# A change to a kernel

A Trainium2 kernel in Tile for eight cores. Each change is traced through the code before it is run; then its result is given, and at the end why.

## The inputs

From the reference program:

~~~python
kernel_name = 'mk_adj_resnorm_d1_adj_r2_60206b'
_drawn_inputs = setup_float32
def setup_float32(seed: int=0):
    np.random.seed(seed)
    _w = jnp.asarray
    def _rec_inputs():
        import jax
        import jax.numpy as jnp
        _gk = jax.random.key(0)
        x = 7.22e-05 + 1 * jax.random.normal(jax.random.fold_in(_gk, 1), (128, 128, 256), jnp.float32)
        _a = jax.random.bernoulli(jax.random.fold_in(_gk, 2), 0.125, (128, 128, 128))
        _a = jnp.logical_or(_a, jnp.swapaxes(_a, -1, -2))
        _a = jnp.logical_or(_a, jnp.eye(128, dtype=bool))
        _af = _a.astype(jnp.float32)
        _af = _af * jax.random.uniform(jax.random.fold_in(_gk, 3), (128, 128, 128), jnp.float32, 0.05, 1)
        adj = _af
        return (x, adj)
    x, adj = _rec_inputs()
    def _L0_gnn_setup():
        import jax, jax.numpy as jnp
        import numpy as np
        EPS_LN = 1e-05
        def hypergraph_conv(x, adj, W, b):
            N, C, _ = adj.shape
            H = (adj != 0).astype(x.dtype)
            w = adj.reshape(N, -1)[:, :C]
            xw = jnp.einsum('ncd,hd->nch', x, W)
            Dn = jnp.einsum('nce,ne->nc', H, w)
            Dn = jnp.where(Dn > 0, 1.0 / Dn, 0.0)
            Be = H.sum(axis=1)
            Be = jnp.where(Be > 0, 1.0 / Be, 0.0)
            m = Be[:, :, None] * jnp.einsum('nce,nch->neh', H, xw)
            out = Dn[:, :, None] * jnp.einsum('nce,neh->nch', H, m)
            return out + b
        def layer_norm(x, g, b):
            mu = jnp.mean(x, axis=-1, keepdims=True)
            var = jnp.var(x, axis=-1, keepdims=True)
            return (x - mu) * jax.lax.rsqrt(var + EPS_LN) * g + b
        key = jax.random.key(0)
        ks = jax.random.split(key, 4)
        N, C, Din, Dh, Dout = (16, 512, 256, 512, 256)
        x = jax.random.normal(ks[0], (N, C, Din), dtype=jnp.float32)
        adj = jax.random.uniform(ks[1], (N, C, C), dtype=jnp.float32, minval=0.1, maxval=1.0)
        W1 = jax.random.normal(ks[2], (Dh, Din), dtype=jnp.float32) * (1.0 / np.sqrt(Din))
        b1 = jnp.zeros((Dh,), dtype=jnp.float32)
        gamma = jnp.ones((Dh,), dtype=jnp.float32)
        beta = jnp.zeros((Dh,), dtype=jnp.float32)
        W2 = jax.random.normal(ks[3], (Dout, Dh), dtype=jnp.float32) * (1.0 / np.sqrt(Dh))
        b2 = jnp.zeros((Dout,), dtype=jnp.float32)
        return {'x': x, 'adj': adj, 'W1': W1, 'b1': b1, 'gamma': gamma, 'beta': beta, 'W2': W2, 'b2': b2}
    _L0_gnn_all = _L0_gnn_setup()
    _L0_gnn_in = {k: v for k, v in _L0_gnn_all.items() if k in ('W1', 'b1', 'gamma', 'beta', 'W2', 'b2')}
    del _L0_gnn_all
    return {'x': x, 'adj': adj, 'L0_gnn_W1': _L0_gnn_in['W1'], 'L0_gnn_b1': _L0_gnn_in['b1'], 'L0_gnn_gamma': _L0_gnn_in['gamma'], 'L0_gnn_beta': _L0_gnn_in['beta'], 'L0_gnn_W2': _L0_gnn_in['W2'], 'L0_gnn_b2': _L0_gnn_in['b2']}
def setup_float32(seed=0):
    import zlib
    import numpy as np
    out = dict(_drawn_inputs(seed))
    spreads = {'L0_gnn_b1': (0.0, 0.1),
     'L0_gnn_gamma': (1.0, 0.2),
     'L0_gnn_beta': (0.0, 0.1),
     'L0_gnn_b2': (0.0, 0.545)}
    factors = {}
    for name, (base, spread) in spreads.items():
        noise = np.random.default_rng([zlib.crc32(name.encode()), seed]).standard_normal(out[name].shape)
        drawn = base * np.exp(spread * noise) if base else spread * noise
        out[name] = jnp.asarray(drawn.astype(out[name].dtype))
    for name, factor in factors.items():
        out[name] = (out[name] * factor).astype(out[name].dtype)
    return out
def setup_inputs():
    return {k: jnp.asarray(v).astype(jnp.bfloat16) for k, v in setup_float32(0).items()}
~~~

## The kernel

This version passes the check below. Lines that stand in the diff are not repeated here, as marked.

~~~python
from concourse import bass, mybir
from concourse.libnrt import ArmIdentity, get_dma_mask_from_physical
import contextlib
AF = mybir.ActivationFunctionType
ALU = mybir.AluOpType
BF = mybir.dt.bfloat16
F32 = mybir.dt.float32
ENG = mybir.EngineType
NCORE = 8
NG = 16
C = 128
D = 256
HID = 512
# ... lines 14 to 22 stand in the diff
    W1, b1 = ins["L0_gnn_W1"], ins["L0_gnn_b1"]
    gamma, beta = ins["L0_gnn_gamma"], ins["L0_gnn_beta"]
    W2, b2 = ins["L0_gnn_W2"], ins["L0_gnn_b2"]
    out = outs[0]
    is0 = nc.sync.partition_id() == 0
    with contextlib.ExitStack() as st:
# ... lines 29 to 38 stand in the diff
        prow = const.tile([12, 128], BF, name="prow")
        W1_sb = const.tile([128, 4, D], BF, name="W1_sb")
        W2_sb = const.tile([128, 2, HID], BF, name="W2_sb")
        b2row = const.tile([1, G, D], BF, name="b2row")
        def load(a, b):
            nc.sync.dma_start(out=adj_sb[:, a:b, :], in_=adj[a:b].rearrange("n c e -> c n e"))
            nc.sync.dma_start(out=x_sb[:, a:b, :], in_=x[a:b].rearrange("n c e -> c n e"))
        nc.scalar.dma_start(out=wrow[:], in_=adj[:, 0, :])
        nc.scalar.dma_start(out=prow[0:4, :], in_=gamma[:].rearrange("(b p) -> b p", p=128))
        nc.scalar.dma_start(out=prow[4:8, :], in_=beta[:].rearrange("(b p) -> b p", p=128))
        nc.scalar.dma_start(out=prow[8:12, :], in_=b1[:].rearrange("(b p) -> b p", p=128))
        for k in range(G):
            nc.scalar.dma_start(out=b2row[:, k, :], in_=b2[:].unsqueeze(0))
        load(0, 2)
        nc.sync.dma_start(out=W1_sb[:], in_=W1.rearrange("(b p) d -> p b d", p=128))
        load(2, 4)
        nc.sync.dma_start(out=W2_sb[:], in_=W2.rearrange("(b p) d -> p b d", p=128))
        load(4, 8)
        load(8, 16)
        ident = const.tile([128, 128], BF, name="ident")
        ident2 = const.tile([128, 128], BF, name="ident2")
        ones = const.tile([128, 128], BF, name="ones")
        twos = const.tile([128, 128], BF, name="twos")
        navg = const.tile([128, 128], BF, name="navg")
        epst = const.tile([128, 1], F32, name="epst")
        nc.vector.memset(epst[:], EPS)
        nc.vector.memset(ones[:], 1.0)
        nc.vector.memset(twos[:], 2.0)
        nc.vector.memset(navg[:], -1.0 / HID)
        warm = const.tile([128, 1], F32, name="warm")
        nc.scalar.activation(out=warm[:], in_=epst[:], func=AF.Sqrt)
        nc.gpsimd.affine_select(out=ident[:], in_=ones[:], compare_op=ALU.is_equal, fill=0.0,
# ... lines 71 to 79 stand in the diff
        W1T = const.tile([128, 2, HID], BF, name="W1T")
        W2T = const.tile([128, 4, D], BF, name="W2T")
        W2g = const.tile([128, 4, D], BF, name="W2g")
# ... lines 83 to 273 stand in the diff
        for k in range(256):
            a = ArmIdentity(k, n=256)
            _PHYS[(k // 128, int(a.logical) % 128)] = a
    return _PHYS[(node, logical % 128)]
def target(arm, r=0):
    lg = int(arm.logical)
    return _arm_of(int(arm) // 128, lg - lg % 8 + r)
def nmask(arm, r):
    src, dst = target(arm, r), target(arm, 0)
    return bin(get_dma_mask_from_physical(src.pa.phys, dst.pa.phys)).count("1")
~~~

## The check

Each version is built for the chip and then run in the instruction-level simulator with its race detector on. The run must end, and the outputs must be finite and agree with the reference within bounds. A version can fail by a data race, a semaphore race, a deadlock, NaN or inf, wrong values, a read of memory that it has not written, or a refusal by the build. The simulator fills memory that was never written with NaN and refuses most reads of bytes that still belong to an earlier tile. Tile gives a tile its slot at its first write; tiles of one tag take their slots in the order in which the code first writes them, while other ready work may be reordered; a deadlock over slots is found when the kernel is built.

## Change 1, to the kernel above

~~~diff
--- before.py
+++ after.py
@@ -14,9 +14,56 @@
 G = 2
 NGR = NG // G
 EPS = 1e-5
+PIECES = [(0, 1), (2, 3), (4, 5), (6,), (7,)]
 def input_shard_spec():
     axes = ("core_a", "core_b", "hbm")
     return {"x": (axes, None, None), "adj": (axes, None, None)}
+class Op:
+    def __init__(self, name, alts, deps, prio, opens=None, frees=None):
+        self.name, self.alts, self.deps, self.prio = name, alts, deps, prio
+        self.opens, self.frees = opens, frees
+        self.start = self.end = self.eng = None
+LAT = {"pe": 200, "act": 140, "dve": 130, "pool": 170, "load": 0}
+def plan(ops, banks, slack):
+    free = {"pe": 0, "act": 0, "dve": 0, "pool": 0, "load": 0}
+    slots = {k: [0] * n for k, n in banks.items()}
+    held = {}
+    left = list(ops)
+    order = []
+    while left:
+        cand = []
+        for op in left:
+            if any(d.end is None for d in op.deps):
+                continue
+            t = max([d.end + LAT[d.eng] if (d.eng, e0) != ("pe", "pe") else d.end
+                     for d in op.deps for e0 in [next(iter(op.alts))]] or [0])
+            if op.opens:
+                s = slots[op.opens[0]]
+                if not s:
+                    continue
+                t = max(t, min(s))
+            fins = {e: max(t, free[e]) + dur for e, (dur, _) in op.alts.items()}
+            e = min(fins, key=fins.get)
+            cand.append((max(t, free[e]), op.prio, e, op))
+        first = min(c[0] for c in cand)
+        best = None
+        for c in cand:
+            if c[0] <= first + slack and (best is None or c[1] < best[1]):
+                best = c
+        t, _, e, op = best
+        dur = op.alts[e][0]
+        op.eng, op.start, op.end = e, t, t + dur
+        free[e] = op.end
+        if op.opens:
+            s = slots[op.opens[0]]
+            s.remove(min(s))
+            held[op.opens[1]] = op.opens[0]
+        if op.frees:
+            slots[held.pop(op.frees)].append(op.end + LAT[e])
+        left.remove(op)
+        order.append(op)
+    order.sort(key=lambda o: o.start)
+    return order
 def kernel(tc, ins, outs):
     nc = tc.nc
     x, adj = ins["x"], ins["adj"]
@@ -29,10 +76,11 @@
         const = st.enter_context(tc.tile_pool(name="const", bufs=1))
         work = st.enter_context(tc.tile_pool(name="work", bufs=3))
         ps = st.enter_context(tc.tile_pool(name="ps", bufs=1, space=bass.MemoryType.PSUM))
-        recv = [const.tile([128, NCORE, G, D], BF, name=f"recv{g}") for g in range(NGR)]
+        recv = [const.tile([128, NCORE, G * len(p), D], BF, name=f"recv{k}") for k, p in enumerate(PIECES)]
+        osb = [const.tile([128, G * len(p), D], BF, name=f"osb{k}") for k, p in enumerate(PIECES)]
         cc = st.enter_context(tc.collective(
             replica_groups=[list(range(NCORE))],
-            shared_outs=[r[:] for r in recv], sems=NGR))
+            shared_outs=[r[:] for r in recv], sems=len(PIECES)))
         adj_sb = const.tile([128, NG, C], BF, name="adj_sb")
         x_sb = const.tile([128, NG, D], BF, name="x_sb")
         wrow = const.tile([NG, C], BF, name="wrow")
@@ -71,9 +119,7 @@
                                 base=0, pattern=[[-1, 128]], channel_multiplier=1)
         nc.gpsimd.affine_select(out=ident2[:], in_=twos[:], compare_op=ALU.is_equal, fill=0.0,
                                 base=0, pattern=[[-1, 128]], channel_multiplier=1)
-        BUFS = {"sa": 2, "pu": 3, "pz": 1, "py": 1, "pm": 1}
-        def bank(name):
-            return ps.tile([128, 512], F32, name=name, tag=name, bufs=BUFS[name])
+        BUFS = {"sa": 2, "pu": 2, "pz": 1, "py": 2, "pm": 1}
         pcol = const.tile([128, 12], F32, name="pcol")
         wcol = const.tile([128, NG], BF, name="wcol")
         gcol, becol, b1col = pcol[:, 0:4], pcol[:, 4:8], pcol[:, 8:12]
@@ -83,191 +129,340 @@
         W2c = const.tile([128, 4, D], BF, name="W2c")
         brep = const.tile([128, 4, 128], BF, name="brep")
         tbc = const.tile([128, D], F32, name="tbc")
-        def params():
-            pp = bank("pm")
-            nc.tensor.matmul(pp[:, 16:32], lhsT=wrow[:], rhs=ident[0:NG, 0:NG], start=True, stop=True)
-            nc.tensor.matmul(pp[:, 0:12], lhsT=prow[:], rhs=ident[0:12, 0:12], start=True, stop=True)
-            nc.vector.tensor_copy(out=wcol[:], in_=pp[:, 16:32])
-            nc.vector.tensor_copy(out=pcol[:], in_=pp[:, 0:12])
-        def weights1():
-            p = bank("pu")[:].bitcast(BF)
-            for db in range(2):
-                for hb in range(4):
-                    k = db * 4 + hb
-                    nc.tensor.transpose(p[:, k * 128:(k + 1) * 128],
-                                        W1_sb[:, hb, db * 128:(db + 1) * 128], ident[:])
-            nc.vector.tensor_copy(out=W1T[:].rearrange("p a b -> p (a b)"), in_=p)
-        def weights2():
-            p = bank("pz")[:].bitcast(BF)
-            for hb in range(4):
-                for ob in range(2):
-                    k = hb * 2 + ob
-                    nc.tensor.transpose(p[:, k * 128:(k + 1) * 128],
-                                        W2_sb[:, ob, hb * 128:(hb + 1) * 128], ident[:])
-            nc.vector.tensor_copy(out=W2T[:].rearrange("p a b -> p (a b)"), in_=p)
-            for hb in range(4):
-                nc.scalar.activation(out=W2g[:, hb, :], in_=p[:, hb * 256:(hb + 1) * 256], func=AF.Copy,
-                                     scale=gcol[:, hb:hb + 1])
-            nc.gpsimd.tensor_tensor(out=brep[:], in0=ones[:].unsqueeze(1).to_broadcast([128, 4, 128]),
-                                    in1=becol.unsqueeze(2).to_broadcast([128, 4, 128]), op=ALU.mult)
-            p = bank("py")
-            for hb in range(4):
-                nc.tensor.matmul(p[:, 0:256], lhsT=navg[:], rhs=W2g[:, hb, :], start=hb == 0, stop=hb == 3)
-            for hb in range(4):
-                nc.tensor.matmul(p[:, 256:512], lhsT=brep[:, hb, :], rhs=W2T[:, hb, :], start=hb == 0, stop=hb == 3)
-            nc.vector.tensor_tensor(out=W2c[:], in0=p[:, 0:256].unsqueeze(1).to_broadcast([128, 4, D]), in1=W2g[:], op=ALU.add)
-            nc.vector.tensor_copy(out=tbc[:], in_=p[:, 256:512])
         T = {}
+        ops = []
+        def bank(tag, key):
+            T[key] = ps.tile([128, 512], F32, name=tag, tag=tag, bufs=BUFS[tag])
+            return T[key]
+        def sb(name, g, shape, dt=BF, bufs=4):
+            T[name, g] = work.tile(shape, dt, name=name, bufs=bufs)
+            return T[name, g]
         def gc(t):
             return t.rearrange("p (a b) -> p a b", a=G)
-        def stage_a(g):
+        def add(name, alts, deps, prio, opens=None, frees=None):
+            op = Op(name, alts, [d for d in deps if d], prio, opens, frees)
+            ops.append(op)
+            return op
+        def mm(n, cols):
+            return n * (27 if cols < 32 else cols * PECOL)
+        nop = (lambda: None)
+        def load_at(t):
+            op = Op("load", {"load": (0, nop)}, [], -1)
+            op.eng, op.start, op.end = "load", t, t
+            return op
+        def params():
+            key = ("pp", 0)
+            def e1():
+                pp = bank("pm", key)
+                nc.tensor.matmul(pp[:, 16:32], lhsT=wrow[:], rhs=ident[0:NG, 0:NG], start=True, stop=True)
+                nc.tensor.matmul(pp[:, 0:12], lhsT=prow[:], rhs=ident[0:12, 0:12], start=True, stop=True)
+            def e2():
+                nc.vector.tensor_copy(out=wcol[:], in_=T[key][:, 16:32])
+                nc.vector.tensor_copy(out=pcol[:], in_=T[key][:, 0:12])
+            a = add("pp", {"pe": (60, e1)}, [load_at(11500)], -5, opens=("pm", key))
+            return add("pcol", {"dve": (160, e2)}, [a], -5, frees=key)
+        def weights1():
+            key = ("w1", 0)
+            def e1():
+                p = bank("pu", key)[:].bitcast(BF)
+                for db in range(2):
+                    for hb in range(4):
+                        k = db * 4 + hb
+                        nc.tensor.transpose(p[:, k * 128:(k + 1) * 128],
+                                            W1_sb[:, hb, db * 128:(db + 1) * 128], ident[:])
+            def e2():
+                nc.vector.tensor_copy(out=W1T[:].rearrange("p a b -> p (a b)"), in_=T[key][:].bitcast(BF))
+            a = add("w1t", {"pe": (860, e1)}, [load_at(13200)], 5, opens=("pu", key))
+            return add("W1T", {"dve": (600, e2)}, [a], 5, frees=key)
+        def weights2(pc):
+            k1, k2 = ("w2", 0), ("w2b", 0)
+            def e1():
+                p = bank("pz", k1)[:].bitcast(BF)
+                for hb in range(4):
+                    for ob in range(2):
+                        k = hb * 2 + ob
+                        nc.tensor.transpose(p[:, k * 128:(k + 1) * 128],
+                                            W2_sb[:, ob, hb * 128:(hb + 1) * 128], ident[:])
+            def e2():
+                nc.vector.tensor_copy(out=W2T[:].rearrange("p a b -> p (a b)"), in_=T[k1][:].bitcast(BF))
+            def e3():
+                for hb in range(4):
+                    nc.scalar.activation(out=W2g[:, hb, :], in_=T[k1][:].bitcast(BF)[:, hb * 256:(hb + 1) * 256],
+                                         func=AF.Copy, scale=gcol[:, hb:hb + 1])
+            def e4():
+                nc.gpsimd.tensor_tensor(out=brep[:], in0=ones[:].unsqueeze(1).to_broadcast([128, 4, 128]),
+                                        in1=becol.unsqueeze(2).to_broadcast([128, 4, 128]), op=ALU.mult)
+            def e5():
+                p = bank("py", k2)
+                for hb in range(4):
+                    nc.tensor.matmul(p[:, 0:256], lhsT=navg[:], rhs=W2g[:, hb, :], start=hb == 0, stop=hb == 3)
+                for hb in range(4):
+                    nc.tensor.matmul(p[:, 256:512], lhsT=brep[:, hb, :], rhs=W2T[:, hb, :],
+                                     start=hb == 0, stop=hb == 3)
+            def e6():
+                nc.vector.tensor_tensor(out=W2c[:], in0=T[k2][:, 0:256].unsqueeze(1).to_broadcast([128, 4, D]),
+                                        in1=W2g[:], op=ALU.add)
+            def e7():
+                nc.vector.tensor_copy(out=tbc[:], in_=T[k2][:, 256:512])
+            a = add("w2t", {"pe": (860, e1)}, [load_at(15300)], 6, opens=("pz", k1))
+            b = add("W2T", {"dve": (600, e2)}, [a], 6)
+            c = add("W2g", {"act": (1432, e3)}, [a, b, pc], 6, frees=k1)
+            d = add("brep", {"pool": (1050, e4)}, [pc], 6)
+            e = add("w2m", {"pe": (1700, e5)}, [b, c, d], 6, opens=("py", k2))
+            f = add("tbc", {"dve": (331, e7)}, [e], 6)
+            return f, add("W2c", {"dve": (1132, e6)}, [e, f], 6, frees=k2)
+        def stage_a(g, pc):
             o = g * G
             s = slice(o, o + G)
-            H = work.tile([128, G, C], BF, name="H")
-            nc.vector.tensor_scalar(out=H[:], in0=adj_sb[:, s, :], scalar1=0.0, scalar2=None, op0=ALU.not_equal)
-            sa = bank("sa")
-            sah = sa[:, 0:128].bitcast(BF)
-            for i in range(G):
-                nc.tensor.transpose(sah[:, i * 128:(i + 1) * 128], H[:, i, :], ident[:])
-            for i in range(G):
-                nc.tensor.matmul(sa[:, 128 + i:129 + i], lhsT=H[:, i, :], rhs=ones[:, 0:1], start=True, stop=True)
-            HT = work.tile([128, G, C], BF, name="HT")
-            nc.vector.tensor_copy(out=HT[:], in_=gc(sah))
-            for i in range(G):
-                nc.tensor.matmul(sa[:, 128 + G + i:129 + G + i], lhsT=HT[:, i, :], rhs=wcol[:, o + i:o + i + 1],
-                                 start=True, stop=True)
-            val = work.tile([128, 2 * G], F32, name="val")
-            nc.vector.tensor_copy(out=val[:], in_=sa[:, 128:128 + 2 * G])
-            safe = work.tile([128, 2 * G], F32, name="safe")
-            nc.vector.scalar_tensor_tensor(out=safe[:], in0=val[:], scalar=0.0, in1=val[:], op0=ALU.is_le, op1=ALU.max)
-            rec = work.tile([128, 2 * G], F32, name="rec")
-            nc.vector.reciprocal(out=rec[:], in_=safe[:])
-            bd = work.tile([128, 2 * G], F32, name="bd")
-            nc.vector.scalar_tensor_tensor(out=bd[:], in0=val[:], scalar=0.0, in1=rec[:], op0=ALU.is_gt, op1=ALU.mult)
-            dg = work.tile([128, G, C], BF, name="dg")
-            nc.gpsimd.tensor_tensor(out=dg[:], in0=ident[:].unsqueeze(1).to_broadcast([128, G, C]),
-                                    in1=bd[:, G:2 * G].unsqueeze(2).to_broadcast([128, G, C]), op=ALU.mult)
-            for i in range(G):
-                nc.tensor.matmul(sa[:, 256 + i * 128:256 + (i + 1) * 128], lhsT=H[:, i, :], rhs=dg[:, i, :],
-                                 start=True, stop=True)
-            HD = work.tile([128, G, C], BF, name="HD")
-            nc.vector.tensor_tensor(out=HD[:], in0=gc(sa[:, 256:512]),
-                                    in1=bd[:, 0:G].unsqueeze(2).to_broadcast([128, G, C]), op=ALU.mult)
-            for i in range(G):
-                nc.tensor.matmul(sa[:, i * 128:(i + 1) * 128], lhsT=HT[:, i, :], rhs=HD[:, i, :], start=True, stop=True)
-            AT = work.tile([128, G, C], BF, name="AT", bufs=4)
-            nc.scalar.copy(out=AT[:], in_=gc(sa[:, 0:256]))
-            px = bank("pu")
-            for db in range(2):
-                for i in range(G):
-                    k = db * G + i
-                    nc.tensor.matmul(px[:, k * 128:(k + 1) * 128], lhsT=x_sb[:, o + i, db * 128:(db + 1) * 128],
-                                     rhs=AT[:, i, :], start=True, stop=True)
-            AX = work.tile([128, 2, G * C], BF, name="AX")
-            nc.scalar.copy(out=AX[:], in_=px[:].rearrange("p (a b) -> p a b", a=2))
-            T[g] = dict(AX=AX, AT=AT)
-        def stage_b(g):
-            AX = T[g]["AX"]
-            R = work.tile([128, 4, G * C], BF, name="R")
-            S = work.tile([128, 4, G * C], BF, name="S")
+            P = PA + g * 10
+            k = ("sa", g)
+            pk = ("px", g)
+            def eH():
+                nc.vector.tensor_scalar(out=sb("H", g, [128, G, C])[:], in0=adj_sb[:, s, :], scalar1=0.0, scalar2=None,
+                                        op0=ALU.not_equal)
+            def eT():
+                sa, H = bank("sa", k), T["H", g]
+                sah = sa[:, 0:128].bitcast(BF)
+                for i in range(G):
+                    nc.tensor.transpose(sah[:, i * 128:(i + 1) * 128], H[:, i, :], ident[:])
+                for i in range(G):
+                    nc.tensor.matmul(sa[:, 128 + i:129 + i], lhsT=H[:, i, :], rhs=ones[:, 0:1], start=True, stop=True)
+            def eHT():
+                nc.vector.tensor_copy(out=sb("HT", g, [128, G, C])[:], in_=gc(T[k][:, 0:128].bitcast(BF)))
+            def eD():
+                for i in range(G):
+                    nc.tensor.matmul(T[k][:, 128 + G + i:129 + G + i], lhsT=T["HT", g][:, i, :],
+                                     rhs=wcol[:, o + i:o + i + 1], start=True, stop=True)
+            def eval_():
+                nc.vector.tensor_copy(out=sb("val", g, [128, 2 * G], F32)[:], in_=T[k][:, 128:128 + 2 * G])
+            def esafe():
+                val = T["val", g]
+                nc.vector.scalar_tensor_tensor(out=sb("safe", g, [128, 2 * G], F32)[:], in0=val[:], scalar=0.0,
+                                               in1=val[:], op0=ALU.is_le, op1=ALU.max)
+            def erec():
+                nc.vector.reciprocal(out=sb("rec", g, [128, 2 * G], F32)[:], in_=T["safe", g][:])
+            def ebd():
+                nc.vector.scalar_tensor_tensor(out=sb("bd", g, [128, 2 * G], F32)[:], in0=T["val", g][:], scalar=0.0,
+                                               in1=T["rec", g][:], op0=ALU.is_gt, op1=ALU.mult)
+            def edg():
+                nc.gpsimd.tensor_tensor(out=sb("dg", g, [128, G, C])[:],
+                                        in0=ident[:].unsqueeze(1).to_broadcast([128, G, C]),
+                                        in1=T["bd", g][:, G:2 * G].unsqueeze(2).to_broadcast([128, G, C]), op=ALU.mult)
+            def edgv():
+                dg = sb("dg", g, [128, G, C])
+                for i in range(G):
+                    nc.vector.tensor_scalar(out=dg[:, i, :], in0=ident[:], scalar1=T["bd", g][:, G + i:G + i + 1],
+                                            scalar2=None, op0=ALU.mult)
+            def epd():
+                for i in range(G):
+                    nc.tensor.matmul(T[k][:, 256 + i * 128:256 + (i + 1) * 128], lhsT=T["H", g][:, i, :],
+                                     rhs=T["dg", g][:, i, :], start=True, stop=True)
+            def eHD():
+                nc.vector.tensor_tensor(out=sb("HD", g, [128, G, C])[:], in0=gc(T[k][:, 256:512]),
+                                        in1=T["bd", g][:, 0:G].unsqueeze(2).to_broadcast([128, G, C]), op=ALU.mult)
+            def eHDa():
+                HD = sb("HD", g, [128, G, C])
+                for i in range(G):
+                    nc.scalar.activation(out=HD[:, i, :], in_=T[k][:, 256 + i * 128:256 + (i + 1) * 128], func=AF.Copy,
+                                         scale=T["bd", g][:, i:i + 1])
+            def epg():
+                for i in range(G):
+                    nc.tensor.matmul(T[k][:, i * 128:(i + 1) * 128], lhsT=T["HT", g][:, i, :],
+                                     rhs=T["HD", g][:, i, :], start=True, stop=True)
+            def eAT():
+                nc.scalar.copy(out=sb("AT", g, [128, G, C], bufs=6)[:], in_=gc(T[k][:, 0:256]))
+            def eATv():
+                nc.vector.tensor_copy(out=sb("AT", g, [128, G, C], bufs=6)[:], in_=gc(T[k][:, 0:256]))
+            def epx():
+                px = bank("pu", pk)
+                for db in range(2):
+                    for i in range(G):
+                        q = db * G + i
+                        nc.tensor.matmul(px[:, q * 128:(q + 1) * 128], lhsT=x_sb[:, o + i, db * 128:(db + 1) * 128],
+                                         rhs=T["AT", g][:, i, :], start=True, stop=True)
+            def eAX():
+                nc.scalar.copy(out=sb("AX", g, [128, 2, G * C])[:], in_=T[pk][:].rearrange("p (a b) -> p a b", a=2))
+            def eAXv():
+                nc.vector.tensor_copy(out=sb("AX", g, [128, 2, G * C])[:], in_=T[pk][:].rearrange("p (a b) -> p a b", a=2))
+            H = add("H", {"dve": (135, eH)}, [load_at(ADJ_AT[g])], P)
+            t = add("T", {"pe": (mm(G, 128) + mm(G, 1), eT)}, [H], P, opens=("sa", k))
+            HT = add("HT", {"dve": (198, eHT)}, [t], P)
+            Dm = add("D", {"pe": (mm(G, 1), eD)}, [HT, pc], P)
+            v = add("val", {"dve": (70, eval_)}, [Dm], P)
+            sf = add("safe", {"dve": (75, esafe)}, [v], P)
+            rc = add("rec", {"dve": (95, erec)}, [sf], P)
+            bd = add("bd", {"dve": (75, ebd)}, [rc], P)
+            dg = add("dg", DGALT(edg, edgv), [bd], P)
+            pd = add("pd", {"pe": (mm(G, 128), epd)}, [dg], P)
+            HD = add("HD", {"dve": (335, eHD), "act": (500, eHDa)}, [pd], P)
+            pg = add("pg", {"pe": (mm(G, 128), epg)}, [HD], P)
+            AT = add("AT", {"act": (264, eAT), "dve": (332, eATv)}, [pg], P, frees=k)
+            px = add("px", {"pe": (mm(2 * G, 128), epx)}, [AT, load_at(X_AT[g])], P, opens=("pu", pk))
+            AX = add("AX", {"act": (478, eAX), "dve": (598, eAXv)}, [px], P, frees=pk)
+            return AT, AX
+        def stage_b(g, AX, w1):
+            P = PB + g * 10
+            Rs, Ss = [], []
             for h2 in range(2):
-                pu = bank("pu")
-                for j in range(2):
+                k = ("pu", g, h2)
+                def eu(k=k, h2=h2):
+                    pu = bank("pu", k)
+                    for j in range(2):
+                        hb = h2 * 2 + j
+                        for db in range(2):
+                            nc.tensor.matmul(pu[:, j * 256:(j + 1) * 256], lhsT=W1T[:, db, hb * 128:(hb + 1) * 128],
+                                             rhs=T["AX", g][:, db, :], start=db == 0, stop=db == 1)
+                def eR(j, k=k, h2=h2):
                     hb = h2 * 2 + j
-                    for db in range(2):
-                        nc.tensor.matmul(pu[:, j * 256:(j + 1) * 256], lhsT=W1T[:, db, hb * 128:(hb + 1) * 128],
-                                         rhs=AX[:, db, :], start=db == 0, stop=db == 1)
-                    nc.scalar.activation(out=R[:, hb, :], in_=pu[:, j * 256:(j + 1) * 256], func=AF.Relu,
+                    if hb == 0:
+                        sb("R", g, [128, 4, G * C])
+                        sb("S", g, [128, 4, G * C])
+                    nc.scalar.activation(out=T["R", g][:, hb, :], in_=T[k][:, j * 256:(j + 1) * 256], func=AF.Relu,
                                          bias=b1col[:, hb:hb + 1])
-                nc.gpsimd.tensor_tensor(out=S[:, h2 * 2:h2 * 2 + 2, :], in0=R[:, h2 * 2:h2 * 2 + 2, :],
-                                        in1=R[:, h2 * 2:h2 * 2 + 2, :], op=ALU.mult)
-            T[g].update(R=R, S=S)
-        def stage_c(g):
+                def eS(eng, h2=h2):
+                    R, S = T["R", g], T["S", g]
+                    q = slice(h2 * 2, h2 * 2 + 2)
+                    eng.tensor_tensor(out=S[:, q, :], in0=R[:, q, :], in1=R[:, q, :], op=ALU.mult)
+                u = add("u", {"pe": (mm(4, 256), eu)}, [AX, w1], P, opens=("pu", k))
+                r0 = add("R", {"act": (358, lambda f=eR: f(0))}, [u] + Rs[:1], P)
+                r1 = add("R", {"act": (358, lambda f=eR: f(1))}, [u, r0], P, frees=k)
+                sq = add("S", SALT(lambda f=eS: f(nc.gpsimd), lambda f=eS: f(nc.vector)), [r0, r1], P)
+                Rs += [r0, r1]
+                Ss.append(sq)
+            return Rs, Ss
+        def stage_c(g, AT, Rs, Ss, tb, w2):
             o = g * G
-            R, S, AT = T[g]["R"], T[g]["S"], T[g]["AT"]
-            pm = bank("pm")
-            for i in range(G):
+            P = PC + g * 10
+            piece = next(i for i, p in enumerate(PIECES) if g in p)
+            ob = (g - PIECES[piece][0]) * G
+            km, kz, ky = ("pm", g), ("pz", g), ("py", g)
+            def epm():
+                pm, R, S = bank("pm", km), T["R", g], T["S", g]
+                for src, c0 in ((R, 0), (S, G)):
+                    for i in range(G):
+                        for hb in range(4):
+                            nc.tensor.matmul(pm[:, c0 + i:c0 + i + 1], lhsT=src[:, hb, i * C:(i + 1) * C],
+                                             rhs=ones[:, 0:1], start=hb == 0, stop=hb == 3)
+            def em1():
+                nc.vector.tensor_copy(out=sb("m1", g, [128, G], F32)[:], in_=T[km][:, 0:G])
+            def emsq():
+                nc.vector.tensor_tensor(out=sb("msq", g, [128, G], F32)[:], in0=T["m1", g][:], in1=T["m1", g][:],
+                                        op=ALU.mult)
+            def ee2():
+                nc.vector.scalar_tensor_tensor(out=sb("e2", g, [128, G], F32)[:], in0=T[km][:, G:2 * G],
+                                               scalar=float(HID), in1=T["msq", g][:], op0=ALU.mult, op1=ALU.max)
+            def evar():
+                nc.vector.tensor_tensor(out=sb("var", g, [128, G], F32)[:], in0=T["e2", g][:], in1=T["msq", g][:],
+                                        op=ALU.subtract)
+            def esd():
+                nc.scalar.activation(out=sb("sd", g, [128, G], F32)[:], in_=T["var", g][:], func=AF.Sqrt,
+                                     bias=epst[:], scale=1.0 / (HID * HID))
+            def ers():
+                nc.vector.reciprocal(out=sb("rs", g, [128, G], F32)[:], in_=T["sd", g][:])
+            def ez(i):
+                if i == 0:
+                    bank("pz", kz)
                 for hb in range(4):
-                    nc.tensor.matmul(pm[:, i:i + 1], lhsT=R[:, hb, i * C:(i + 1) * C], rhs=ones[:, 0:1],
-                                     start=hb == 0, stop=hb == 3)
-            for i in range(G):
-                for hb in range(4):
-                    nc.tensor.matmul(pm[:, G + i:G + i + 1], lhsT=S[:, hb, i * C:(i + 1) * C], rhs=ones[:, 0:1],
-                                     start=hb == 0, stop=hb == 3)
-            m1 = work.tile([128, G], F32, name="m1")
-            nc.vector.tensor_copy(out=m1[:], in_=pm[:, 0:G])
-            msq = work.tile([128, G], F32, name="msq")
-            nc.vector.tensor_tensor(out=msq[:], in0=m1[:], in1=m1[:], op=ALU.mult)
-            e2 = work.tile([128, G], F32, name="e2")
-            nc.vector.scalar_tensor_tensor(out=e2[:], in0=pm[:, G:2 * G], scalar=float(HID), in1=msq[:],
-                                           op0=ALU.mult, op1=ALU.max)
-            var = work.tile([128, G], F32, name="var")
-            nc.vector.tensor_tensor(out=var[:], in0=e2[:], in1=msq[:], op=ALU.subtract)
-            sd = work.tile([128, G], F32, name="sd")
-            nc.scalar.activation(out=sd[:], in_=var[:], func=AF.Sqrt, bias=epst[:], scale=1.0 / (HID * HID))
-            rs = work.tile([128, G], F32, name="rs")
-            nc.vector.reciprocal(out=rs[:], in_=sd[:])
-            Z = work.tile([128, G, D], BF, name="Z")
-            pz = bank("pz")
-            for i in range(G):
-                for hb in range(4):
-                    nc.tensor.matmul(pz[:, i * 256:(i + 1) * 256], lhsT=R[:, hb, i * C:(i + 1) * C],
+                    nc.tensor.matmul(T[kz][:, i * 256:(i + 1) * 256], lhsT=T["R", g][:, hb, i * C:(i + 1) * C],
                                      rhs=W2c[:, hb, :], start=hb == 0, stop=hb == 3)
-            for i in range(G):
-                nc.vector.scalar_tensor_tensor(out=Z[:, i, :], in0=pz[:, i * 256:(i + 1) * 256],
-                                               scalar=rs[:, i:i + 1], in1=tbc[:], op0=ALU.mult, op1=ALU.add)
-            py = bank("py")
-            nc.tensor.matmul(py[:], lhsT=ident2[:], rhs=x_sb[:, o:o + G, :], start=True, stop=False)
-            nc.tensor.matmul(py[:], lhsT=ones[0:1, :], rhs=b2row[:], start=False, stop=False)
-            for i in range(G):
-                nc.tensor.matmul(py[:, i * 256:(i + 1) * 256], lhsT=AT[:, i, :], rhs=Z[:, i, :], start=False, stop=i == G - 1)
-            st6 = work.tile([128, G, 6], F32, name="st6")
-            mv = work.tile([128, G, 2], F32, name="mv")
-            for i in range(G):
-                nc.vector.bn_stats(out=st6[:, i, :], in_=py[:, i * 256:(i + 1) * 256])
-                nc.vector.bn_aggr(out=mv[:, i, :], in_=st6[:, i, :])
-            sd2 = work.tile([128, G], F32, name="sd2")
-            nc.scalar.activation(out=sd2[:], in_=mv[:, :, 1], func=AF.Sqrt, bias=epst[:])
-            rs2 = work.tile([128, G], F32, name="rs2")
-            nc.vector.reciprocal(out=rs2[:], in_=sd2[:])
-            nm = work.tile([128, G], F32, name="nm")
-            nc.vector.scalar_tensor_tensor(out=nm[:], in0=mv[:, :, 0], scalar=-1.0, in1=rs2[:], op0=ALU.mult, op1=ALU.mult)
-            O = work.tile([128, G, D], BF, name="O", bufs=4)
-            for i in range(G):
-                nc.scalar.activation(out=O[:, i, :], in_=py[:, i * 256:(i + 1) * 256], func=AF.Identity,
-                                     bias=nm[:, i:i + 1], scale=rs2[:, i:i + 1])
-            T[g]["O"] = O
+            def eZ(i):
+                if i == 0:
+                    sb("Z", g, [128, G, D])
+                nc.vector.scalar_tensor_tensor(out=T["Z", g][:, i, :], in0=T[kz][:, i * 256:(i + 1) * 256],
+                                               scalar=T["rs", g][:, i:i + 1], in1=tbc[:], op0=ALU.mult, op1=ALU.add)
+            def epre():
+                py = bank("py", ky)
+                nc.tensor.matmul(py[:], lhsT=ident2[:], rhs=x_sb[:, o:o + G, :], start=True, stop=False)
+                nc.tensor.matmul(py[:], lhsT=ones[0:1, :], rhs=b2row[:], start=False, stop=False)
+            def ey(i):
+                nc.tensor.matmul(T[ky][:, i * 256:(i + 1) * 256], lhsT=T["AT", g][:, i, :], rhs=T["Z", g][:, i, :],
+                                 start=False, stop=i == G - 1)
+            def ebn(i):
+                if i == 0:
+                    sb("st6", g, [128, G, 6], F32)
+                    sb("mv", g, [128, G, 2], F32)
+                nc.vector.bn_stats(out=T["st6", g][:, i, :], in_=T[ky][:, i * 256:(i + 1) * 256])
+            def eba():
+                for i in range(G):
+                    nc.vector.bn_aggr(out=T["mv", g][:, i, :], in_=T["st6", g][:, i, :])
+            def esd2():
+                nc.scalar.activation(out=sb("sd2", g, [128, G], F32)[:], in_=T["mv", g][:, :, 1], func=AF.Sqrt,
+                                     bias=epst[:])
+            def ers2():
+                nc.vector.reciprocal(out=sb("rs2", g, [128, G], F32)[:], in_=T["sd2", g][:])
+            def enm():
+                nc.vector.scalar_tensor_tensor(out=sb("nm", g, [128, G], F32)[:], in0=T["mv", g][:, :, 0], scalar=-1.0,
+                                               in1=T["rs2", g][:], op0=ALU.mult, op1=ALU.mult)
+            def eO(i):
+                nc.scalar.activation(out=osb[piece][:, ob + i, :], in_=T[ky][:, i * 256:(i + 1) * 256],
+                                     func=AF.Identity, bias=T["nm", g][:, i:i + 1], scale=T["rs2", g][:, i:i + 1])
+            def eOv(i):
+                nc.vector.tensor_scalar(out=osb[piece][:, ob + i, :], in0=T[ky][:, i * 256:(i + 1) * 256],
+                                        scalar1=T["rs2", g][:, i:i + 1], scalar2=T["nm", g][:, i:i + 1],
+                                        op0=ALU.mult, op1=ALU.add)
+            pm = add("pm", {"pe": (mm(8 * G, 1), epm)}, Rs + Ss, P, opens=("pm", km))
+            m1 = add("m1", {"dve": (70, em1)}, [pm], P)
+            ms = add("msq", {"dve": (70, emsq)}, [m1], P)
+            e2 = add("e2", {"dve": (70, ee2)}, [ms], P, frees=km)
+            va = add("var", {"dve": (70, evar)}, [e2], P)
+            sd = add("sd", {"act": (190, esd)}, [va], P)
+            rs = add("rs", {"dve": (80, ers)}, [sd], P)
+            z0 = add("z", {"pe": (mm(4, 256), lambda: ez(0))}, Rs + [w2], P, opens=("pz", kz))
+            z1 = add("z", {"pe": (mm(4, 256), lambda: ez(1))}, [z0], P)
+            Z0 = add("Z", {"dve": (396, lambda: eZ(0))}, [z1, rs, tb], P)
+            Z1 = add("Z", {"dve": (396, lambda: eZ(1))}, [z1, rs, tb, Z0], P, frees=kz)
+            pr = add("pre", {"pe": (mm(2, 512), epre)}, [z1], P, opens=("py", ky))
+            y0 = add("y", {"pe": (mm(1, 256), lambda: ey(0))}, [pr, Z0, AT], P)
+            y1 = add("y", {"pe": (mm(1, 256), lambda: ey(1))}, [y0, Z1], P)
+            b0 = add("bn", {"dve": (335, lambda: ebn(0))}, [y1], P)
+            b1 = add("bn", {"dve": (335, lambda: ebn(1))}, [y1, b0], P)
+            ba = add("ba", {"dve": (230, eba)}, [b0, b1], P)
+            s2 = add("sd2", {"act": (190, esd2)}, [ba], P)
+            r2 = add("rs2", {"dve": (80, ers2)}, [s2], P)
+            nm = add("nm", {"dve": (75, enm)}, [r2], P)
+            oo = {"act": (451, lambda: eO(0)), "dve": (460, lambda: eOv(0))}
+            o2 = {"act": (451, lambda: eO(1)), "dve": (460, lambda: eOv(1))}
+            if g < NGR - 1:
+                del oo["dve"], o2["dve"]
+            O0 = add("O", oo, [nm], P)
+            O1 = add("O", o2, [nm, O0] if g < NGR - 1 else [nm], P, frees=ky)
+            if g == PIECES[piece][-1]:
+                add("send", {"pool": (2000, lambda: send(piece))}, [O0, O1], PS + g * 10)
         outr = out.rearrange("(r n) c d -> c r n d", r=NCORE)
-        def send(g):
-            o, O = g * G, T[g]["O"]
+        def send(k):
+            o, n, O = PIECES[k][0] * G, G * len(PIECES[k]), osb[k]
             for arm in tc.SwitchCoreId([ENG.Pool], n=256):
                 rank = int(arm.logical) % 8
                 if rank == 0:
-                    cc.wait_entry_barrier(synchronizes=[recv[g][:]])
-                    cc.wait_inc(cc.sems[g], sum(nmask(arm, r) for r in range(1, 8)), acquire=[recv[g][:]])
+                    cc.wait_entry_barrier(synchronizes=[recv[k][:]])
+                    cc.wait_inc(cc.sems[k], sum(nmask(arm, r) for r in range(1, 8)), acquire=[recv[k][:]])
                 else:
                     dst = target(arm)
-                    cc.remote_dma(recv[g][:, rank], O[:], remote_sem=cc.sems[g], pid=dst.pa.pnc,
+                    cc.remote_dma(recv[k][:, rank], O[:], remote_sem=cc.sems[k], pid=dst.pa.pnc,
                                   routing_id=arm.pa.rid,
                                   dma_engine_mask=get_dma_mask_from_physical(arm.pa.phys, dst.pa.phys))
-            nc.sync.dma_start(out=outr[:, 0, o:o + G, :], in_=O[:], cond=is0)
+            nc.sync.dma_start(out=outr[:, 0, o:o + n, :], in_=O[:], cond=is0)
             for r in range(1, NCORE):
-                nc.sync.dma_start(out=outr[:, r, o:o + G, :], in_=recv[g][:, r], cond=is0)
-        params()
-        stage_a(0)
-        weights1()
-        stage_a(1)
-        weights2()
-        stage_b(0)
+                nc.sync.dma_start(out=outr[:, r, o:o + n, :], in_=recv[k][:, r], cond=is0)
+        PECOL = 0.513
+        PA, PB, PC, PS = 20, 10, 0, 0
+        ADJ_AT = [11400, 13300, 16000, 16000, 17500, 17500, 17500, 17500]
+        X_AT = [12400, 14200, 16700, 16700, 18500, 18500, 18500, 18500]
+        def SALT(p, v):
+            return {"pool": (1107, p), "dve": (340, v)}
+        def DGALT(p, v):
+            return {"pool": (569, p), "dve": (326, v)}
+        pc = params()
+        w1 = weights1()
+        tb, w2 = weights2(pc)
         for g in range(NGR):
-            stage_c(g)
-            if g + 1 < NGR:
-                stage_b(g + 1)
-            if g > 0:
-                send(g - 1)
-            if g + 2 < NGR:
-                stage_a(g + 2)
-        send(NGR - 1)
+            AT, AX = stage_a(g, pc)
+            Rs, Ss = stage_b(g, AX, w1)
+            stage_c(g, AT, Rs, Ss, tb, w2)
+        order = plan(ops, BUFS, 60)
+        with tc.manual_schedule(engines={ENG.PE, ENG.Activation, ENG.DVE, ENG.Pool}):
+            for op in order:
+                op.alts[op.eng][1]()
 _PHYS = {}
 def _arm_of(node, logical):
     if not _PHYS:
~~~

### Trace

1. Hunks in order.
   - Hunk 1 adds `PIECES`, class `Op`, `LAT` and `plan`, a Python list scheduler with model times.
   - Hunk 2 replaces four or more `recv{g}` buffers by five, adds five `osb{k}` buffers, and sets `sems=len(PIECES)`.
   - Hunk 3 changes PSUM tags: `pu` 3 to 2, `py` 1 to 2.
   - Hunk 4 turns every stage into closures registered by `add`. Work tiles come from `sb(...)` with `bufs=4` (`AT` has 6). `send(k)` works per piece. At the end the closures run in planned order inside `tc.manual_schedule(engines={ENG.PE, ENG.Activation, ENG.DVE, ENG.Pool})`.

2. PSUM count. `sa` 2 + `pu` 2 + `pz` 1 + `py` 2 + `pm` 1 = 8 tiles of 512 fp32, one 2 KiB bank each. The Trainium skill's page "PSUM — Partial Sum Buffer" gives 8 banks per partition, so it fits exactly, as 2+3+1+1+1 did.

3. Sends. Piece 0 covers groups 0 and 1, so `o=0`, `n=4`; piece 2 has `o=8`, `n=4`; piece 4 is group 7, `o=14`, `n=2`. `recv[k]` is [128, 8, n, 256], and `recv[k][:, rank]` matches `osb[k]`. In `eO`, `ob=(g-PIECES[piece][0])*G` is 0 or 2 in a pair. The send is added at the last group and depends on that group's `O0` and `O1`; the earlier group's `osb` writes are ordered by data if they are emitted first. Each piece has its own semaphore. Nothing wrong appears here.

4. New names. `PECOL`, `PA`, `ADJ_AT`, `SALT` and `DGALT` are assigned before `stage_a` or `stage_b` is called. The lambdas bind `f=eR` and `f=eS` by default argument, and `k`, `h2` are defaults too, so late binding is closed.

5. PSUM slots in the plan. Once a tag's first slots are taken, `if op.opens:` takes a slot only once an op with `frees` has been placed, at `op.end + LAT[e]`. For `w2`, the freeing `W2g` has `W2T` among its dependencies, so both readers precede the next opener. PSUM reuse is modelled.

6. SBUF slots in the plan. Does `plan` know about the four slots of a work tag? The `H` op is `add("H", {"dve": (135, eH)}, [load_at(ADJ_AT[g])], P)`: no `opens`, no dependency on an earlier group. Its tile is `sb("H", g, [128, G, C])`, so `bufs=4`. The last reader of `H[g]` is `epd`, `lhsT=T["H", g][:, i, :]`. Hence `H[4]` and later each need some earlier group's `pd` to be done, and the plan does not see that. `ADJ_AT` gives 17500 for groups 4 to 7. Whether this bites depends on the planned order, so the model has to be run.

7. First trip of the model.
   - `H0` 11400–11535, `pp` 11500–11560, `T0` 11665–11850, `pcol` 11760–11920, `HT0` 12050–12248, `D0` 12378–12432.
   - `val0`, `safe0`, `rec0` end at 13132; `bd0` 13262–13337; `H1` 13337–13472.
   - `w1t` holds PE 13200–14060. `dg0` finishes sooner on DVE, 13472–13798.
   - `pd0` 14060–14191, `T1` 14191–14376, `W1T` on DVE 14260–14860, `HD0` on ACT 14391–14891.
   - `HT1` 14860–15058, `pg0` 15031–15162, `D1` 15188–15242, `AT0` on ACT 15362–15626; the `sa` slot returns at 15766.

8. Middle trip.
   - `w2t` holds PE 15300–16160. `val1`, `safe1`, `rec1` end at 15942.
   - `H2` 16000–16135, `bd1` 16135–16210, `px0` on PE 16160–16423, `H3` 16210–16345.
   - `W2T` (priority 6) takes DVE 16360–16960, so `dg1` goes to Pool, 16340–16909.
   - `T2` 16423–16608. `T3` has no `sa` slot until `AT1`.
   - `AX0` on ACT 16623–17101. `HT2` on DVE 16960–17158.
   - `pd1` 17079–17210. `W2g` has only ACT and holds it 17101–18533.
   - `u` of group 0: 17241–17766 and 17766–18291, priority 10, ahead of `D2` (priority 40). So `D2` is 18291–18345 and `val2` cannot start before 18545.

9. DVE between those points. `HD1` goes to DVE, 17410–17745. From 17745 the remaining DVE candidates are only the `H` ops: `val2` waits for `D2`, `HT3` for `T3`, the `S` squares for `R` on the busy ACT, and `tbc`/`W2c` for `W2g`. So `H4` 17745–17880, `H5` 17880–18015, `H6` 18015–18150, `H7` 18150–18285. All sort before `val2`, `safe2`, `rec2` and `bd2` on DVE.

10. Slots for tag `H`. `H0`–`H3` fill four. `H4` takes the slot freed by `pd0` (14191) and `H5` that of `pd1` (17210); both readers are already emitted. `H6` needs another release. `H2` is held until `pd2`, `H3` until `pd3`, while `H4` and `H5` have not begun their own chains. Neither release is behind it.

11. Does the cycle close? `pd2` depends on `dg2`, which depends on `bd2`, which depends on `rec2`, `safe2`, `val2`. These four have only a `"dve"` alternative, and the emitted order puts them after `H6` on DVE. With DVE in the listed manual engines, `H6` waits for `pd2`, and `pd2` waits for DVE ops behind `H6`. That is a closed cycle.

12. How sensitive is it? Escape would need `H6` planned after the DVE ops that `pd2` depends on. Yet `plan` adds 130 to each DVE to DVE dependency, more than the slack of 60, so even an earlier `D2` would leave gaps in which a ready `H6` is placed. `val2` to `pd2` alone takes over a thousand units. Small errors in the hand run do not move the result. The single assumption is that the manual schedule keeps emission order on DVE.

13. Remaining places. `AT` with 6 buffers and the stage-c tiles with 4 follow long dependency chains and look less exposed. `eOv` uses two fp32 [128,1] scalars of one dtype, legal by "VectorE: DVE Perf Modes" in the Trainium skill. `eS` on Pool reads only SBUF.

14. Weighing. The `H` slot cycle comes from the fixed emission order and is independent of timing in the machine, so it is met at build, ahead of any runtime fault. No race or value fault was found. The forecast is a deadlock over slots: the sixth `H` reuse sits on DVE ahead of the work that would free its slot.

Verdict before the run: it deadlocks (chance of passing: 7 in 100).

### Result

The version deadlocked.

~~~text
concourse.bass_interp.DeadlockException: Deadlock detected!
Tile H_283 (needed by I-284, InstTensorScalarPtr from kernel.py::221) is waiting for a slot of tag 'H' (without tag= or offset=, a tile's tag is its name) of pool 'work' (bufs=4); all of that tag's slots are held by H_238, H_247, H_274, H_281.
If the tiles on a line above must be live at the same time, raise bufs= for their tag or give some of them another tag.
Core 0, ins I-286, InstTensorScalarPtr from kernel.py::221 deadlocked waiting for instruction I-284, InstTensorScalarPtr from kernel.py::221 to start in instruction I-286
Core 0, ins I-295, InstTensorCopy from kernel.py::275 deadlocked waiting for instruction I-286, InstTensorScalarPtr from kernel.py::221 to start in instruction I-295
Core 0, ins I-306, InstTensorCopy from kernel.py::237 deadlocked waiting for instruction I-295, InstTensorCopy from kernel.py::275 to start in instruction I-306
Core 0, ins I-309, InstTensorScalarPtr from kernel.py::240 deadlocked waiting for instruction I-306, InstTensorCopy from kernel.py::237 to complete in instruction I-309
Core 0, ins I-311, InstReciprocal from kernel.py::243 deadlocked waiting for instruction I-309, InstTensorScalarPtr from kernel.py::240 to complete in instruction I-311
Core 0, ins I-313, InstTensorTensor from kernel.py::325 deadlocked waiting for instruction I-311, InstReciprocal from kernel.py::243 to start in instruction I-313
Core 0, ins I-315, InstTensorScalarPtr from kernel.py::245 deadlocked waiting for instruction I-311, InstReciprocal from kernel.py::243 to complete in instruction I-315
Core 0, ins I-315, InstTensorScalarPtr from kernel.py::245 deadlocked waiting for instruction I-306, InstTensorCopy from kernel.py::237 to complete in instruction I-315
Core 0, ins I-315, InstTensorScalarPtr from kernel.py::245 deadlocked waiting for instruction I-313, InstTensorTensor from kernel.py::325 to start in instruction I-315
Core 0, ins I-318, InstTensorScalarPtr from kernels/tile_own_6b25cbe
~~~

## Trying a fix

Steps 6 and 10 to 12 found this. H_283 (I-284) finds all four H slots held, and I-306, I-309, I-311 and I-315 (`val`, `safe`, `rec`, `bd`) queue behind it. `plan` models no work slots, so every `sb` tag, `AT` included, needs one slot per group.

~~~diff
--- before.py
+++ after.py
@@ -135,5 +135,5 @@
             T[key] = ps.tile([128, 512], F32, name=tag, tag=tag, bufs=BUFS[tag])
             return T[key]
-        def sb(name, g, shape, dt=BF, bufs=4):
+        def sb(name, g, shape, dt=BF, bufs=NGR):
             T[name, g] = work.tile(shape, dt, name=name, bufs=bufs)
             return T[name, g]
@@ -271,7 +271,7 @@
                                      rhs=T["HD", g][:, i, :], start=True, stop=True)
             def eAT():
-                nc.scalar.copy(out=sb("AT", g, [128, G, C], bufs=6)[:], in_=gc(T[k][:, 0:256]))
+                nc.scalar.copy(out=sb("AT", g, [128, G, C])[:], in_=gc(T[k][:, 0:256]))
             def eATv():
-                nc.vector.tensor_copy(out=sb("AT", g, [128, G, C], bufs=6)[:], in_=gc(T[k][:, 0:256]))
+                nc.vector.tensor_copy(out=sb("AT", g, [128, G, C])[:], in_=gc(T[k][:, 0:256]))
             def epx():
                 px = bank("pu", pk)
~~~

Each `sb` tag is allocated once per group, eight times, so with eight slots no work tile waits for another's release. PSUM slots are already planned. Space is the new cost: about 102 KiB of constants and receive buffers plus 68 KiB of large work tiles and some small ones, under roughly 208 KiB usable. A fault in the sends, which the build never reached, could still show. Passing is likely. Chance of passing: 80 in 100.

The patched version passed the check.

The run confirms that the build gets past the slot deadlock and the outputs agree; the patched version was not run on a chip. It cures the fault and keeps the planned order, at the price of SBUF space. The try's "every `sb` tag, `AT` included, needs one slot per group" is too strong: in group order, `HT` reuse follows `AT`, which frees one of two `sa` slots. The run does not show that the `AT` hunks were needed.

## Why change 1 failed

A tile waits at its first write for a free slot of its tag, and `tc.manual_schedule` keeps the planned order on the listed engines, so an order that ignores slots can put a tile ahead of the work that frees its slot. The slot rule is the message's. The passing kernel had three `H` slots, but emitted each group's `H` readers before the next group's `H`, with no manual order. The build stops while ordering instructions, so nothing reaches a chip.

The trace in hindsight. The forecast was right. Steps 9 to 11 decided it: `H4` to `H7` placed on DVE before `val2`, and the `H6` slot behind `pd2`.

Step 8 is false in "So `D2` is 18291–18345 and `val2` cannot start before 18545". `pg1` (priority 30, ready at 17875) takes PE first, to 18422; `D2` is 18422–18476, and `val2` waits for `eATv` of group 1 on DVE, to 18954. The cycle stands.

Step 14 is false in "the sixth `H` reuse": `H6` is the seventh `H` tile and the third reuse of a slot.

Step 12's assumption that DVE keeps emission order is borne out by the message's chain of start waits.

To carry over. When a planner fixes engine order by hand, list every tag whose slots it does not model, and check that each reuse has a release of an earlier tile that no other reuse has taken and that waits for nothing queued behind the reuse. A slot for every tile of the tag also suffices, where the space allows it.
